# A change to a kernel

A Trainium2 kernel in Tile. Each change is traced through the code before it is run; then its result is given, and at the end why.

## The inputs

From the reference program:

~~~python
kernel_name = 'mk_sandwich_d1_jaxref_r8_52352d'
_drawn_inputs = setup_inputs
def setup_inputs(seed: int=0):
    np.random.seed(seed)
    _w = jnp.asarray
    def _L0_attn_setup():
        import jax, jax.numpy as jnp
        import numpy as np
        import math
        B, T, E = (2, 256, 256)
        G, QPG, D = (4, 4, 128)
        def sinusoidal_pe(t, d, dtype):
            pos = jnp.arange(t, dtype=jnp.float32)[:, None]
            i = jnp.arange(0, d, 2, dtype=jnp.float32)
            inv_freq = jnp.exp(-(jnp.log(10000.0) * i / d))
            ang = pos * inv_freq
            pe = jnp.zeros((t, d), dtype=jnp.float32)
            pe = pe.at[:, 0::2].set(jnp.sin(ang)).at[:, 1::2].set(jnp.cos(ang))
            return pe.astype(dtype)
        key = jax.random.key(seed)
        ks = jax.random.split(key, 6)
        s = lambda fan_in: 1.0 / math.sqrt(fan_in)
        return {'x': jax.random.normal(ks[0], (B, T, E), dtype=jnp.float32), 'wq': jax.random.uniform(ks[1], (E, G * QPG * D), jnp.float32, -s(E), s(E)), 'bq': jax.random.uniform(ks[2], (G * QPG * D,), jnp.float32, -s(E), s(E)), 'wkv': jax.random.uniform(ks[3], (E, 2 * G * D), jnp.float32, -s(E), s(E)), 'bkv': jax.random.uniform(ks[4], (2 * G * D,), jnp.float32, -s(E), s(E)), 'wo': jax.random.uniform(ks[5], (G * QPG * D, E), jnp.float32, -s(G * QPG * D), s(G * QPG * D))}
    _L0_attn_in = _L0_attn_setup()
    def _L0_ffn_setup():
        import jax, jax.numpy as jnp
        import numpy as np
        H = 256
        F = 176
        E = 64
        TOP_K = 6
        CAP = 64
        SCALE = 1.0
        F_SH = 2 * F
        B, S = (1, 256)
        key = jax.random.key(seed)
        ks = jax.random.split(key, 8)
        s = 0.02
        return {'hidden_states': jax.random.normal(ks[0], (B, S, H), jnp.float32), 'gate_w': jax.random.normal(ks[1], (E, H), jnp.float32) * s, 'w_gate': jax.random.normal(ks[2], (E, H, F), jnp.float32) * s, 'w_up': jax.random.normal(ks[3], (E, H, F), jnp.float32) * s, 'w_down': jax.random.normal(ks[4], (E, F, H), jnp.float32) * s, 'sh_gate': jax.random.normal(ks[5], (F_SH, H), jnp.float32) * s, 'sh_up': jax.random.normal(ks[6], (F_SH, H), jnp.float32) * s, 'sh_down': jax.random.normal(ks[7], (H, F_SH), jnp.float32) * s}
    _L0_ffn_in = _L0_ffn_setup()
    _d = {'L0_attn_x': _L0_attn_in['x'], 'L0_attn_wq': _L0_attn_in['wq'], 'L0_attn_bq': _L0_attn_in['bq'], 'L0_attn_wkv': _L0_attn_in['wkv'], 'L0_attn_bkv': _L0_attn_in['bkv'], 'L0_attn_wo': _L0_attn_in['wo'], 'L0_ffn_gate_w': _L0_ffn_in['gate_w'], 'L0_ffn_w_gate': _L0_ffn_in['w_gate'], 'L0_ffn_w_up': _L0_ffn_in['w_up'], 'L0_ffn_w_down': _L0_ffn_in['w_down'], 'L0_ffn_sh_gate': _L0_ffn_in['sh_gate'], 'L0_ffn_sh_up': _L0_ffn_in['sh_up'], 'L0_ffn_sh_down': _L0_ffn_in['sh_down']}
    _x0 = _d['L0_attn_x']
    _d['L0_attn_x'] = jax.random.normal(jax.random.fold_in(jax.random.key(seed), 1), (8, 512, 256), dtype=_x0.dtype)
    del _x0
    return _d
def setup_inputs(seed=0):
    import zlib
    import numpy as np
    out = dict(_drawn_inputs(seed))
    spreads = {}
    factors = {'L0_attn_bq': 2.822,
     'L0_ffn_gate_w': 3.506,
     'L0_ffn_w_gate': 2.861,
     'L0_ffn_w_up': 2.748,
     'L0_ffn_w_down': 2.758}
    for name, (base, spread) in spreads.items():
        noise = np.random.default_rng([zlib.crc32(name.encode()), seed]).standard_normal(out[name].shape)
        drawn = base * np.exp(spread * noise) if base else spread * noise
        out[name] = jnp.asarray(drawn.astype(out[name].dtype))
    for name, factor in factors.items():
        out[name] = (out[name] * factor).astype(out[name].dtype)
    return out
~~~

## The kernel

This version passes the check below. Parts that the changes do not touch are left out, as marked.

~~~python
import itertools
import math
from contextlib import ExitStack
import concourse.bass as bass
import concourse.tile as tile
from concourse import mybir
from concourse._compat import with_exitstack
from concourse.bass import ds, ts
from concourse.masks import make_identity
F32 = mybir.dt.float32
U32 = mybir.dt.uint32
I32 = mybir.dt.int32
# ... lines 13 to 16 left out
P = 128
B, T, E = 8, 512, 256
NT = B * T
NI = T // P
BS = 32
HALF = P // 2
NB = 5
NC = E // P
G, QPG, D = 4, 4, 128
NH = G * QPG
NX, F, TOPK, CAP = 64, 176, 6, 64
FC = F // 2
NM = NX // 2
FSH = 2 * F
SH_CHUNKS = [(0, 128), (128, 128), (256, 96)]
EPS = 1e-5
NEG = -3.0e38
BIG = 3.0e38
ROW = E + NX
WARM = 14
EARLY = 5
ET_ROWS = EARLY * T
# ... lines 39 to 44 stand in the diff
    nc = tc.nc
    PSUM = bass.MemoryType.PSUM
    const = ctx.enter_context(tc.tile_pool(name="const", bufs=1))
    dram = ctx.enter_context(tc.tile_pool(name="dram", bufs=1, space=bass.MemoryType.DRAM))
    small = ctx.enter_context(tc.tile_pool(name="small", bufs=4))
    ps_s = ctx.enter_context(tc.tile_pool(name="ps_s", bufs=3, space=PSUM))
    ps_m = ctx.enter_context(tc.tile_pool(name="ps_m", bufs=3, space=PSUM))
    ps_o = ctx.enter_context(tc.tile_pool(name="ps_o", bufs=1, space=PSUM))
    ex_d = [dram.tile([P, QPG, NB * HALF], F32, tag=f"ex{n}_d", name=f"ex{n}_d") for n in range(2)]
    exr_d = [dram.tile([P, NI, NC * NI * BS], F32, tag=f"exr{n}_d", name=f"exr{n}_d") for n in range(2)]
    x1_d = dram.tile([NT, E], F32, tag="x1_d", name="x1_d")
    xg_d = dram.tile([ET_ROWS + 1, ROW], F32, tag="xg_d", name="xg_d")
# ... lines 57 to 62 stand in the diff
    make_identity(nc, ident)
    mhalf = const.tile([P, NI], F32, tag="mhalf", name="mhalf")
    nc.gpsimd.memset(mhalf, -0.5)
    mhalf_abs = const.tile([P, NI], F32, tag="mhalf_abs", name="mhalf_abs")
    nc.gpsimd.memset(mhalf_abs, 0.5)
    def norm_scales(tiles, name, order=range(NI)):
        n = len(tiles)
        st = small.tile([P, n, 6], F32, tag="st", name=f"st_{name}")
        for i in order:
            nc.vector.bn_stats(st[:, i, :], tiles[i])
# ... lines 73 to 90 left out
    def rows_of(d, first):
        return d[first : first + T, :].rearrange("(i p) e -> p i e", p=P)
    def normalize(dst, src, mv, rs, i):
        nc.vector.tensor_scalar(dst, src, mv[:, i, 0:1], rs[:, i : i + 1], ALU.subtract, ALU.mult)
    def on_act(dst, src):
        nc.scalar.copy(dst, src)
    def on_dve(dst, src):
        nc.vector.tensor_copy(dst, src)
    def transpose_rows(dst, rows, name):
        for c in range(NC):
            pt = ps_s.tile([P, T], F32, tag="s", name=f"pt_{name}_{c}")
            for i in range(NI):
                nc.tensor.transpose(pt[:, ts(i, P)], rows[:, i, ts(c, P)], ident)
            (on_act, on_dve)[c](dst[:, c, :], pt)
    readings, next_rows = [], []
    def exchange_rows(dst, rows, blocks, ex):
# ... lines 107 to 109 left out
        for a in range(NI):
            nc.sync.dma_start(out=ex[:, a, :].rearrange("(k s) f -> s k f", s=BS),
                              in_=blocks[ts(a, BS)].rearrange("s k c i t -> s k (c i t)"))
        readings.append(lambda: nc.sync.dma_start(out=dst().rearrange("p a c i t -> p (a c i t)"),
                                                  in_=ex.rearrange("p a f -> p (a f)")))
    def in_order(xt, c):
        return xt[:, c, :] if len(xt.shape) == 3 else xt[:, :, c, :, :].rearrange("p a i t -> p i a t")
    def as_taken(out, xt):
        return out if len(xt.shape) == 3 else out.rearrange("p (i a t) -> p i a t", i=NI, a=NI)
    with ExitStack() as part:
        def pool(name, bufs):
            return part.enter_context(tc.tile_pool(name=name, bufs=bufs))
        wpool = pool("weights", 1)
        p1 = pool("p1", 1)
        p2 = pool("p2", 2)
# ... lines 125 to 128 left out
        def load(ap, shape, name):
            t = wpool.tile(shape, F32, tag=name, name=name)
            nc.sync.dma_start(out=t, in_=ap)
            return t
        def load_x(b):
            t = p2.tile([P, NI, E], F32, tag="x", name=f"x_{b}")
            rows = x[ts(b, T), :].rearrange("(i p) e -> p i e", p=P)
# ... lines 136 to 144 left out
            nc.tensor.matmul(warm[:, :P], lhsT=ident, rhs=ident, start=True, stop=True)
        wkv_sb = wpool.tile([P, NC, G, 2, D], F32, tag="wkv_sb", name="wkv_sb")
        for c in range(NC):
            (nc.sync, nc.scalar)[c].dma_start(out=wkv_sb[:, c], in_=wkv[ts(c, P), :].rearrange("p (g k d) -> p g k d", g=G, k=2))
        wq_first = wpool.tile([P, NC, QPG * D], F32, tag="wq_sb0", name="wq_sb0")
        nc.scalar.dma_start(out=wq_first, in_=wq[:, : QPG * D].rearrange("(c p) n -> p c n", p=P))
        bk_sb = load(bk_t, [D, G], "bk_sb")
        bq_sb = load(bq_t, [D, NH], "bq_sb")
        pe_sb = load(pe_t, [D, T], "pe_sb")
# ... lines 154 to 160 stand in the diff
            nc.sync.dma_start(out=t[:, :, FSH:],
                              in_=gate_wt.rearrange("(c p) n -> p c n", p=P)[:, :, ts(half, NX // 2)])
        sd_sb = wpool.tile([P, len(SH_CHUNKS), E], F32, tag="sd_sb", name="sd_sb")
        for n, (f0, fw) in enumerate(SH_CHUNKS):
            nc.sync.dma_start(out=sd_sb[:fw, n, :], in_=sh_down_t[ds(f0, fw), :])
        mask = wpool.tile([P, T], F32, tag="mask", name="mask")
        nc.gpsimd.memset(mask, 0.0)
        for h in range(QPG):
            square = mask[ts(h, BS), T - BS :]
            nc.gpsimd.affine_select(out=square, in_=square, pattern=[[-1, BS]], compare_op=ALU.is_ge,
                                    fill=NEG, base=0, channel_multiplier=1)
        weighed = [wpool.tile([P, NB + 1, NI, 2, BS], F32, tag=f"e{at}", name=f"e{at}") for at in range(2)]
        identb = wpool.tile([P, P], BF16, tag="identb", name="identb")
        nc.vector.tensor_copy(identb, ident)
        sorting = p3.tile([P, 2 * (CAP + T // 2) + T // 2], F32, tag="wgu_late", name="sorting", bufs=1)
        keyrow = sorting[:, 2 * (CAP + T // 2) :]
        offs = wpool.tile([P, 1], F32, tag="offs", name="offs")
        own = wpool.tile([P, 1], F32, tag="own", name="own")
        ones = wpool.tile([P, P], BF16, tag="ones", name="ones")
        upto = wpool.tile([P, P], BF16, tag="upto", name="upto")
        places = wpool.tile([P, CAP], F32, tag="places", name="places")
        turn = wpool.tile([1, NM], F32, tag="turn", name="turn")
        def constants():
            for half in range(2):
                nc.gpsimd.iota(keyrow[ts(half, NX), :], pattern=[[-1, T // 2]], base=NT - half * (T // 2),
                               channel_multiplier=0, allow_small_or_imprecise_dtypes=True)
            for odd in range(2):
                nc.gpsimd.memset(offs[ts(odd, CAP), :], float(NT + odd * (ET_ROWS + CAP)))
                nc.gpsimd.iota(own[ts(odd, CAP), :], pattern=[[0, 1]], base=0, channel_multiplier=1,
# ... lines 190 to 200 left out
        def zeros():
            zero = p1.tile([P, ROW], F32, tag="hid", name="zero")
# ... lines 203 to 205 left out
            yield
            for r in range(ET_ROWS + CAP, 2 * (ET_ROWS + CAP), P):
                n = min(P, 2 * (ET_ROWS + CAP) - r)
                nc.sync.dma_start(out=y_d[r : r + n, :], in_=zero[:n, :E])
                yield
        NK = B * NH
        seqs = {}
        live = {}
        po = {}
        def prepare(b):
            s = seqs[b] = {"kt": {}, "v": {}}
# ... lines 217 to 220 left out
            def normal():
                mv, rs = s.pop("scales")
                s["xn"] = p1.tile([P, NI, E], F32, tag="xn", name=f"xn_{b}")
                for i in range(NI):
                    normalize(s["xn"][:, i, :], s["x"][:, i, :], mv, rs, i)
            def turn():
                if 0 < b <= EARLY + 1:
                    blocks = p1.tile([P, NI, NC, NI, BS], F32, tag="y", name=f"xb_a{b}")
                    def rows():
                        s["rows"] = p1.tile([P, NI, NC, NI, BS], F32, tag="y", name=f"xr_a{b}")
                        return s["rows"]
                    exchange_rows(rows, s["xn"], blocks, exr_d[0])
                    return
                s["xnt"] = p2.tile([P, NC, T], F32, tag="xnt", name=f"xnt_{b}")
                transpose_rows(s["xnt"], s["xn"], f"a{b}")
            def sort():
                s["xnt"] = p2.tile([P, NC, T], F32, tag="xnt", name=f"xnt_{b}")
                for c in range(NC):
                    nc.gpsimd.tensor_copy(as_taken(s["xnt"][:, c, :], s["rows"]), in_order(s["rows"], c))
            yield rows
            yield scales
            yield normal
            yield turn
            if 0 < b <= EARLY + 1:
                yield sort
        def keys(b, g):
            s = seqs[b]
            pk = bank([P, T], f"pk_{b}_{g}")
            for c in range(NC):
                nc.tensor.matmul(pk, lhsT=wkv_sb[:, c, g, 0, :], rhs=s["xnt"][:, c, :], start=c == 0, stop=c == NC - 1)
            kt = s["kt"][g] = p2.tile([D, T], F32, tag="kt", name=f"kt_{b}_{g}")
# ... lines 252 to 262 left out
        def group_step(k):
            b, n = divmod(k, NH)
            g, step = n // QPG + 1, n % QPG
# ... lines 266 to 279 left out
        def queries(k):
            half, pair = divmod(k, 2)
# ... lines 282 to 307 left out
        def sides_of(t, c):
            tiles = t[:, c, :].rearrange("p (u v) -> p u v", v=P)
# ... lines 310 to 322 left out
        def product(out, factor, first=False, last=False):
            nc.tensor.matmul(out, lhsT=factor[0], rhs=factor[1], start=first, stop=last, skip_group_check=True)
        def ask(k):
            group, pair = k // QPG + 1, k % QPG // 2
# ... lines 327 to 346 left out
            tiles = pe_sb.rearrange("d (u v) -> d u v", v=P)
# ... lines 348 to 368 left out
        def ask_fourth(k):
            l = asked[k]
            product(l["back"][:, 1], l["f"][4], last=True)
        def answer_fourth(k):
            l = asked.pop(k)
            total(l, 1, 0, l["back"][:, 1])
        by_rows = {}
        def rows_at(k):
            flat = p2.tile([P, NB * 2 * P], F32, tag="rows", name=f"by_rows_{k}")
            nc.gpsimd.memset(flat, 0.0)
            by_rows[k], first = [], 0
            for n, _ in units_of(k)[3]:
                w = key_blocks(n) * P
                by_rows[k].append(flat[:, first : first + 2 * w].rearrange("p (r c t) -> p r c t", r=2, t=BS))
                first += 2 * w
# ... lines 384 to 387 left out
        def blocks_of(k, q):
# ... lines 389 to 391 left out
            first = NI * (end - key_blocks(row // 2))
            return weighed[k % 2].rearrange("p j a r t -> p (j a) r t")[:, first : first + row + 1, r, :]
        def scores(k, q):
            b, g, m, _ = units_of(k)
# ... lines 396 to 401 left out
            psc = ps_s.tile([P, T], F32, tag="s", name=f"psc_{k}_{q}")
            nc.tensor.matmul(psc[:, :w], lhsT=halves[k // 2][:, at, :, :].rearrange("d h t -> d (h t)"),
                             rhs=seqs[b]["kt"][g][:, :w], start=True, stop=True)
            e = blocks_of(k, q)
            nc.vector.tensor_tensor_reduce(
                out=e, in0=psc[:, :w].rearrange("p (c t) -> p c t", t=BS),
                in1=mask[:, T - w :].rearrange("p (c t) -> p c t", t=BS), scale=-1.0 / math.sqrt(D), scalar=BIG,
# ... lines 409 to 411 left out
        def weigh(k):
# ... lines 413 to 415 left out
            engine = nc.gpsimd if k < NK - 1 else nc.vector
# ... lines 417 to 419 left out
        def placed(k):
            first = 0
            for n, end in units_of(k)[3]:
                count = key_blocks(n)
                yield n, end, first, count
                first += count
        def turned(k):
            eb = p2.tile([P, NI, NB, 2, BS], F32, tag="eb", name=f"eb_{k}")
            for _, end, first, count in placed(k):
                nc.vector.transpose(eb[:, :, first : first + count, :, :].rearrange("p a j r t -> p j a r t"),
                                    weighed[k % 2][:, end - count : end, :, :, :])
            ex = ex_d[k % 2]
            for h in range(QPG):
                nc.sync.dma_start(out=ex[:, h, :].rearrange("(a s) f -> s a f", s=BS),
                                  in_=eb[ts(h, BS)].rearrange("s a j r t -> s a (j r t)"))
            while readings:
                readings.pop()()
            l = live[k]
            l["et"] = p2.tile([P, QPG, NB, HALF], F32, tag="et", name=f"et_{k}")
            nc.sync.dma_start(out=l["et"].rearrange("s h j f -> s (h j f)"), in_=ex.rearrange("p h f -> p (h f)"))
            while next_rows:
                next_rows.pop()()
        def turned_at_once(k, evictions=(on_act, on_dve) * 2):
            l = live[k]
            et = l["et"] = p2.tile([P, QPG, NB, HALF], F32, tag="et", name=f"et_{k}")
            rows = et.rearrange("p h j (r t) -> p (j r) h t", t=BS)
            terms = [by_rows[k][u][:, r, ts(j, NI), :].rearrange("p c t -> p (c t)")
                     for u, (_, _, _, count) in enumerate(placed(k)) for j in range(count) for r in range(2)]
            for n in range(0, len(terms), NI):
                some = terms[n : n + NI]
                pt = ps_s.tile([P, NI, QPG, BS], F32, tag="s", name=f"pe_{k}_{n}")
                for at, e in enumerate(some):
                    nc.tensor.transpose(pt[:, at, :, :].rearrange("p h t -> p (h t)"), e, ident)
                evictions[n // NI](rows[:, n : n + len(some), :, :], pt[:, : len(some), :, :])
        def mix(k):
            b, g, m, _ = units_of(k)
            et = live.pop(k)["et"]
            pav = [bank([P, QPG, 2, HALF], f"pav_{k}")] * 2
            if k == NK - 1:
                pav[1] = bank([P, QPG, 2, HALF], f"pav_{k}_1")
            for n, _, first, count in placed(k):
                for j in range(count):
# ... lines 462 to 472 stand in the diff
                    nc.scalar.activation(ao, pav[n // NI][:, :, n % 2, :], AF.Identity, bias=bias)
        results = {}
        def tiles_at(j):
            return (1, 2) if j % 2 else (0, 3)
        def project(j, i):
# ... lines 478 to 498 stand in the diff
        def best(dst, src):
            for r in range(0, CAP, 8):
                nc.vector.max(dst[:, r : r + 8], src)
                if r + 8 < CAP:
                    nc.vector.match_replace(out=src, in_to_replace=dst[:, r : r + 8], in_values=src,
                                            imm_value=0.0)
                yield
        def route(b, xg, l):
            lg = l.pop("lg")
            pg = bank([P, NI, NX], f"pg_{b}")
            for i in range(NI):
                nc.tensor.transpose(pg[:, i, :], lg[:, ts(i, P)], ident[:NX, :NX])
            most = small.tile([P, NI], F32, tag="most", name=f"most_{b}")
            nc.vector.tensor_reduce(most, pg, AX.X, ALU.max, negate=True)
            sc = p1.tile([P, NI, NX], F32, tag="sc", name=f"sc_{b}")
# ... lines 514 to 517 left out
            yield
# ... lines 519 to 521 left out
            left = p1.tile([P, NI, NX], F32, tag="sc", name=f"left_{b}")
# ... lines 523 to 526 left out
            yield
# ... lines 528 to 531 left out
            chosen = p1.tile([P, NI, NX], BF16, tag="chosen", name=f"chosen_{b}")
            nc.vector.tensor_scalar(chosen, left, 0.0, None, ALU.is_lt)
            if b >= EARLY:
                yield
                pp = bank([P, NI + 1, NX], f"pp_{b}")
                for i in range(NI + 1):
                    terms = [(ones, j) for j in range(i)] + [(upto, i)] * (i < NI)
                    for n, (w, j) in enumerate(terms):
# ... lines 540 to 542 left out
                at = table["places"] = p1.tile([P, NI, NX], F32, tag="sc", name=f"places_{b}")
                nc.vector.tensor_add(at, pp[:, :NI, :], base.unsqueeze(1).to_broadcast([P, NI, NX]))
                nc.vector.tensor_mul(at, at, chosen)
                if b + 1 < B:
                    table["base"] = p1.tile([P, NX], F32, tag="base", name=f"base_{b + 1}", bufs=2)
# ... lines 548 to 550 left out
                yield
                return
            nc.sync.dma_start(out=rows_of(xg_d, b * T), in_=xg[:, :, :ROW])
            yield
            pc = bank([P, 2, P], f"pc_{b}")
            for j in range(NI):
                nc.tensor.matmul(pc[ts(j // 2, NX), j % 2, :], lhsT=chosen[:, j, :], rhs=identb,
# ... lines 558 to 562 left out
            nc.vector.scalar_tensor_tensor(now[:, CAP:], keyrow, float(-b * T), pc.rearrange("p j t -> p (j t)"),
                                           ALU.add, ALU.mult)
            keyed[0] = keys_at(b + 1)
            yield
            yield from best(keyed[0][:, :CAP], now)
        def tables():
            room = p2.tile([P, T], F32, tag="gt", name="tables", bufs=1)
# ... lines 570 to 575 left out
            first = room[:NX, 2 * CAP : 3 * CAP]
            yield
            for n, _ in enumerate(best(first, both)):
                if n % 2:
                    yield
            pk = bank([P, NM], "pslot")
            cols = ident[:NX, :NX].rearrange("p (m k) -> p k m", k=2)
            for odd in range(2):
                nc.tensor.matmul(pk[ts(odd, CAP), :], lhsT=first, rhs=cols[:, odd, :], start=True, stop=True)
# ... lines 585 to 593 left out
        def free_slots():
            first, both = table["first"], table["room"][:NX, : 2 * CAP]
# ... lines 596 to 697 left out
        def marks(m, scores, places_, name, pool, tag):
            at = small.tile([P, 2, NI, 2], F32, tag="at", name=f"at_{name}")
# ... lines 700 to 702 left out
            shape = [P, NI, 2, CAP]
# ... lines 704 to 716 left out
        def turn_scores(marked, name, pool, tag, bufs=None):
# ... lines 718 to 723 left out
        def experts():
# ... lines 725 to 727 left out
            for m in range(NM + 5):
# ... lines 729 to 744 left out
                yield
        def output(b, y, x1):
# ... lines 747 to 750 left out
            yield
# ... lines 752 to 755 left out
            yield
            nc.sync.dma_start(out=rows_of(out, b * T), in_=x1)
            yield
        def finish(b, tags):
            ys = [q.tile([P, NI, E], F32, tag=tag, name=f"y{n}_{b}") for n, (q, tag) in enumerate(tags[:2])]
            for k in range(2):
                nc.scalar.dma_start(out=ys[k], in_=rows_of(y_d, k * (ET_ROWS + CAP) + b * T))
                yield
# ... lines 764 to 766 left out
            yield
            yield from output(b, ys[0], x1)
# ... lines 769 to 772 left out
        def shared(b, xt2, l, tags="mmmmmm"):
            hid = p1.tile([P, len(SH_CHUNKS), T], F32, tag="hid", name=f"hid_{b}")
            tags, todo = iter(tags), {}
            def part(py, n, tiles=range(NI)):
                fw = SH_CHUNKS[n][1]
                for i in tiles:
                    nc.tensor.matmul(py[i // 2][:, i % 2, :], lhsT=hid[:fw, n, ts(i, P)], rhs=sd_sb[:fw, n, :],
                                     start=n == 2 and i % 2 == 0, stop=False, skip_group_check=True)
            def late(py):
                l["y"] = p1.tile([P, NI, E], F32, tag="y", name=f"y_{b}")
                for i in range(NI):
                    nc.tensor.matmul(py[i // 2][:, i % 2, :], lhsT=l["gt"][:, ts(i, P)], rhs=l["dd"], start=False,
                                     stop=True, skip_group_check=True)
                    if i % 2:
                        on_act(l["y"][:, i - 1 : i + 1, :], py[i // 2])
                nc.sync.dma_start(out=rows_of(ly_d, b * T - ET_ROWS), in_=l["y"])
            l |= {"late": late, "part": part, "hidden": lambda n: todo.pop(n)()}
            for n, (f0, fw) in reversed(list(enumerate(SH_CHUNKS))):
                mw = min(P, fw + NX // 2)
                pgu = []
                for w_sb, name in ((sg_sb, "psg"), (su_sb, "psu")):
                    tag = next(tags)
                    pp = (bank([P, T], f"{name}_{b}_{n}") if tag == "m" else
                          ps_s.tile([P, T], F32, tag=tag, name=f"{name}_{b}_{n}"))
                    for c in range(NC):
                        nc.tensor.matmul(as_taken(pp[:mw, :], xt2), lhsT=w_sb[:, c, ds(f0, mw)], rhs=in_order(xt2, c),
                                         start=c == 0, stop=c == NC - 1)
                    pgu.append(pp)
                gs = (p2.tile([P, T], F32, tag="qt", name=f"gs_{b}_{n}") if b == B - 2 and n == 0 else
                      p2.tile([P, T], F32, tag="gs", name=f"gs_{b}_{n}", bufs=1))
                if b < B - 1:
                    nc.scalar.activation(gs[:fw, :], pgu[0][:fw, :], AF.Tanh, scale=0.5)
                if fw < P:
                    l["lg"] = p1.tile([NX, T], F32, tag="y", name=f"lg_{b}")
                    on_act(l["lg"][: NX // 2, :], pgu[0][fw:, :])
                    on_act(l["lg"][NX // 2 :, :], pgu[1][fw:, :])
                if b == B - 1:
# ... lines 810 to 814 left out
                yield
                if b != B - 2 or n == 2:
                    todo.pop(n)()
                    yield
            if b >= B - 2:
                return
            def products(i, py, first, last):
                for n, (f0, fw) in enumerate(SH_CHUNKS):
                    nc.tensor.matmul(py, lhsT=hid[:fw, n, ts(i, P)], rhs=sd_sb[:fw, n, :], start=first and n == 0,
                                     stop=last and n == len(SH_CHUNKS) - 1, skip_group_check=True)
            y = l["y"] = p1.tile([P, NI, E], F32, tag="y", name=f"y_{b}")
            for n in range(2):
                py = bank([P, 2, E], f"py_{b}_{n}")
                for k in range(2):
                    i = 2 * n + k
                    products(i, py[:, k, :], k == 0, b < EARLY)
                    if b >= EARLY:
                        nc.tensor.matmul(py[:, k, :], lhsT=l["gt"][:, ts(i, P)], rhs=l["dd"], start=False, stop=True,
                                         skip_group_check=True)
                on_act(y[:, ts(n, 2), :], py)
            yield
# ... lines 836 to 844 stand in the diff
            def scales(src, name):
                l["scales"] = norm_scales(tiles_of(src), f"{name}{b}")
            def residual_sums():
                mv, rs = l.pop("scales")
                shift = shifts(mv, rs, f"o{b}") if b < EARLY else None
                for i in range(NI):
                    if b < EARLY:
                        scale_on_act(l["o"][:, i, :], l["o"][:, i, :], rs, shift, i)
                    else:
                        normalize(l["o"][:, i, :], l["o"][:, i, :], mv, rs, i)
                for i in range(NI):
                    nc.gpsimd.tensor_add(xt[:, i, :], xt[:, i, :], l["o"][:, i, :])
            def store():
                (nc.scalar if b < EARLY else nc.sync).dma_start(out=rows_of(x1_d, b * T), in_=xt)
            def rows():
                mv, rs = l.pop("scales")
                l["xg"] = p1.tile([P, NI, ROW], F32, tag="xg", name=f"xg_{b}")
                shift = shifts(mv, rs, f"f{b}") if b < EARLY else None
                for i in range(NI):
                    if b < EARLY and i % 2:
                        scale_on_act(l["xg"][:, i, :E], xt[:, i, :], rs, shift, i)
                    else:
                        normalize(l["xg"][:, i, :E], xt[:, i, :], mv, rs, i)
            def turn():
                if b < EARLY - 1:
                    l["xt2"] = p1.tile([P, NI, NC, NI, BS], F32, tag="xt2", name=f"xt2_{b}")
                    blocks = p1.tile([P, NI, NC, NI, BS], F32, tag="xn", name=f"xb_f{b}")
                    exchange_rows(lambda: l["xt2"], l["xg"], blocks, exr_d[1])
                    return
                l["xt2"] = p1.tile([P, NC, T], F32, tag="xt2", name=f"xt2_{b}")
                transpose_rows(l["xt2"], l["xg"], f"f{b}")
            def gate():
                l["r"] = route(b, l["xg"], l)
                next(l["r"])
            def shared_gate():
                l["f"] = shared(b, l["xt2"], l, "mmmmss" if b == B - 2 else "msmsms")
                next(l["f"])
            def go(which, n=1):
                return lambda: [next(l[which]) for _ in range(n)]
            steps = {
                "2D": copies, "3M": lambda: scales(l["o"], "o"), "4A": residual_sums,
                "5M": lambda: scales(xt, "f"), "5B": store, "6A": rows,
                "6M": turn, "7A": shared_gate, "7B": go("f"), "8A": gate,
                "8D": go("r"), "9D": go("r"),
            }
            def choice_behind(steps):
                choose, then = steps.pop("8D"), steps.get("9A", lambda: None)
                return steps | {"9A": lambda: (choose(), then())}
            if b == B - 2:
                steps["6D"] = steps.pop("6M")
            if b < B - 2:
                steps |= {"9A": go("f"), "9B": go("f"), "11A": go("f"), "11B": go("f")}
            if b < EARLY:
                steps |= {"10A": go("r"), "10D": go("r", 2),
                          "11D": go("r", 2), "12A": go("f"), "12D": go("r", 2), "13A": go("f"), "13D": go("r", 2)}
                steps["7M"], steps["7D"] = steps.pop("7A"), steps.pop("7B")
                if b == EARLY - 1:
                    steps["6D"] = steps.pop("6M")
                    return choice_behind(steps)
                steps = choice_behind(steps)
                return {
                    f"{int(at[:-1]) + (int(at[:-1]) > 6)}{at[-1]}": step for at, step in steps.items()}
            def mark():
                l["marks"] = marks(table["m"], l["xg"][:, :, E:ROW], table["places"], b, p1, "y")
            def gather_rows():
                gather("late", [(l["xg"], l["marks"][0])])
                l["gt"] = turn_scores(l.pop("marks")[1], b, *((p1, "xn") if b == EARLY else (p2, "gt", 1)))
            def begin_output():
                x1 = residual(b, p1, "xn") if b == EARLY else xt
                l["out"] = output(b, l["y"], x1)
                next(l["out"])
# ... lines 916 to 918 left out
            steps = choice_behind(steps) | {
                "10A": go("r"), "10B": mark, "10D": gather_rows, "11D": lambda: gate_up("late"),
                "12A": lambda: gate_up_hidden("late"), "12D": lambda: turn_hidden("late"), "13A": down_late,
            }
            if b < B - 2:
                return steps | {"13B": go("f"), "13D": lambda: [next(l["f"]), begin_output()],
                                "14B": go("out"), "15A": go("out")}
            steps["l"] = l
            steps["shared"], steps["output"] = go("f"), lambda: next(l["out"]) if "out" in l else begin_output()
            return steps
        def last_part(before):
            b, xt, sums = B - 1, seqs[B - 1]["x"], po.pop(B - 1)
# ... lines 931 to 933 left out
            mv, rs = norm_scales([sums[i // 2][:, i % 2, :] for i in range(NI)], f"o{b}", (3, 2, 0, 1))
            next(other["f"])
            xt2 = p2.tile([P, NC, T], F32, tag="rows", name=f"xt2_{b}")
# ... lines 937 to 947 left out
            xg = p1.tile([P, NI, ROW], F32, tag="xg", name=f"xg_{b}")
            for i in range(NI):
                if i % 2:
                    scale_on_act(xg[:, i, :E], xt[:, i, :], rs, fshift, i)
                else:
                    normalize(xg[:, i, :E], xt[:, i, :], mv, rs, i)
            other["hidden"](1)
            transpose_rows(xt2, xg, f"f{b}")
            for i in range(NI):
                nc.gpsimd.tensor_scalar(xt[:, i, :], xt[:, i, :], shift[:, i : i + 1], 1.0, ALU.add, ALU.mult)
            other["part"](py6, 0)
            f = shared(b, xt2, l, "msmsms")
            next(f)
            other["part"](py6, 1)
            r = route(b, xg, l)
            next(r)
            other["late"](py6)
            next(r)
            next(r)
            next(f)
            next(f)
            next(r)
            marked = marks(table["m"], xg[:, :, E:ROW], table["places"], b, p2, "xnt")
            next(f)
            next(f)
            gather("late", [(xg, marked[0])])
            gt = turn_scores(marked[1], b, p2, "kt")
            gate_up("late")
            output6()
            py = l["py"] = [ps_o.tile([P, 2, E], F32, tag=f"o{n}", name=f"py_{b}_{n}") for n in range(2)]
            l["part"](py, 2)
            l["part"](py, 1)
            gate_up_hidden("late")
            next(f)
            output6()
            turn_hidden("late")
            l["part"](py, 0, (0, 1))
            output6()
            down("late")
            l["part"](py, 0, (2, 3))
            for i in range(NI):
                nc.tensor.matmul(py[i // 2][:, i % 2, :], lhsT=gt[:, ts(i, P)], rhs=pairs["late"]["dd"],
                                 start=False, stop=True, skip_group_check=True)
            return py, xt
        def last_output(py, x1):
            b = B - 1
# ... lines 994 to 1007 left out
            y = p2.tile([P, NI, E], F32, tag="xnt", name=f"y_{b}")
# ... lines 1009 to 1020 left out
        def finish_early():
            rows = [finish(b, EARLY_TAGS + [[(p1, "xn"), (p2, "xnt")][b % 2]]) for b in range(EARLY)]
            def at(n, mixed):
                for b, first in reversed(list(enumerate(FINISHED_AT))):
                    if first <= n <= first + 3 if mixed else n in (first, first + 2):
                        next(rows[b])
            return at
        units = list(prepare(0))
        assert len(units) == 4
        for u in units[:2]:
            u()
        constants()
        for u in units[2:]:
            u()
        keys(0, 0)
        queries(0)
# ... lines 1037 to 1043 stand in the diff
        def side(s, place):
            behind.pop(f"{s}{place}", lambda: None)()
        for k in range(NK):
            b, s = divmod(k, NH)
            active = k >= EARLY * NH + 14
            if k == NK - 5:
                rows_at(NK - 2)
                rows_at(NK - 1)
            scores(k, 3)
            scores(k, 2)
# ... lines 1054 to 1059 stand in the diff
                next(routed, None)
            scores(k, 1)
            scores(k, 0)
            if in_pairs(k - 1):
                answer(k - 1)
            if in_pairs(k - 2):
                answer_fourth(k - 2)
            quiet = in_pairs(k) and not (b and s in ((10, 12) if b < EARLY else (12,)))
            if quiet:
                projections(k)
                ask(k)
            if k == NK - 1:
                projections(k)
                turned_at_once(k - 1, (on_dve,) * NI)
# ... lines 1074 to 1079 stand in the diff
            if k < NK - 1 and not quiet:
                projections(k)
            side(s, "B")
            asked_for = {2: (4, 5), 3: (6,), 4: (7,)}.get(k, (k + 2,) if JOINED_TO * QPG <= k + 2 < NK else ())
            if active and s == 3:
                for q in asked_for:
                    queries(q)
                asked_for = ()
            if active and not finishing:
                next(routed, None)
            if s == 9 and b <= EARLY + 1:
                next(ahead)()
            for q in asked_for:
                queries(q)
            if in_pairs(k):
                if not quiet:
                    ask(k)
                ask_sum(k)
            if in_pairs(k - 1):
                ask_rest(k - 1)
            if finishing:
                finish_at(k - finishing, True)
            side(s, "M")
# ... lines 1103 to 1108 stand in the diff
                ask_fourth(k - 1)
            if b <= EARLY and s == 8:
                next(ahead)()
            if active and not finishing:
                next(routed, None)
            for _ in range((0, 0, 1, 1, 1, 1, 0, 0, 0, 0, 0, 0, 2, 2, 2, 2, 2, 2, 2, 2, 2, 1, 1)[k] if k < NH + 7 else 0):
                next(zeroing, None)
            if k in (1, 4, 7, 10):
                join_heads({1: 2, 4: 3, 7: 0, 10: 1}[k])
            if k == 2 or s == 11 and b < EARLY:
                join_rows(b + 1 if s == 11 else 0)
            if k == FIRST_FREE:
                work = table["work"]
                table["rest"] = nc.values_load(work[0:1, 0:1], min_val=0, max_val=NM - 1)
                table["m"] = nc.values_load(work[0:1, 1:2], (ET.DVE, ET.SP), min_val=0, max_val=NM - 1)
                pairs["late"] = {"m": table["m"], "wgu_at": {"tag": "wgu_late", "bufs": 1},
                                 "wd_at": {"tag": "wd_late", "bufs": 1}}
                load_gate_up("late")
            if k == FIRST_FREE + 2:
# ... lines 1128 to 1133 stand in the diff
            if s in ((6, 8, 9) if b == EARLY + 1 else (10,) if b <= EARLY else ()):
                next(ahead)()
            if k not in (2, 3):
                group_step(k)
            twice = active and k > EARLY * NH + NH
            if twice and not finishing:
                next(routed, None)
            if finishing:
                finish_at(k - finishing, False)
            if active and not finishing and "all" in pairs:
                finish_at, finishing = finish_early(), k
        mix(NK - 2)
        for i in tiles_at(NK // 2 - 2):
            project(NK // 2 - 2, i)
        turned_at_once(NK - 1)
        mix(NK - 1)
        for i in reversed(tiles_at(NK // 2 - 1)):
            project(NK // 2 - 1, i)
        sums, *last = last_part(behind)
        order.close()
        with tc.For_i(0, table["rest"], 1) as n:
# ... lines 1155 to 1159 left out
            for b in range(EARLY, B):
                q, tag = [(p1, "hid"), (wpool, "e0"), (wpool, "e1")][b - EARLY]
                xg = q.tile([P, NI, LROW], F32, tag=tag, name=f"rest_xg_{b}")
                nc.sync.dma_start(out=xg, in_=rows_of(lxg_d, b * T - ET_ROWS))
                q, tag = [(p1, "y"), (p2, "x"), (p1, "xt2")][b - EARLY]
                mark, marked = marks(m, xg[:, :, E:ROW], xg[:, :, ROW:], f"rest_{b}", q, tag)
                parts.append((xg, mark))
                gts.append(turn_scores(marked, f"rest_{b}", p2, *(("kt",) if b > EARLY else ("gt", 1))))
# ... lines 1168 to 1172 left out
            for i in range(NI):
                nc.tensor.matmul(sums[i // 2][:, i % 2, :], lhsT=gts[-1][:, ts(i, P)], rhs=pairs["late"]["dd"],
                                 start=False, stop=True, skip_group_check=True)
            for b in range(EARLY, B - 1):
                y = p2.tile([P, NI, E], F32, tag="xnt", name=f"rest_y_{b}")
                nc.sync.dma_start(out=y, in_=rows_of(ly_d, b * T - ET_ROWS))
                for i in range(NI):
                    py = bank([P, E], f"rest_py_{b}_{i}")
                    nc.tensor.matmul(py, lhsT=gts[b - EARLY][:, ts(i, P)], rhs=pairs["late"]["dd"], start=True, stop=True)
                    nc.vector.tensor_add(y[:, i, :], y[:, i, :], py)
                nc.sync.dma_start(out=rows_of(ly_d, b * T - ET_ROWS), in_=y)
                for _ in output(b, y, residual(b, p1, "xn")):
                    pass
        with tc.manual_schedule(engines={ET.PE, ET.DVE, ET.Activation, ET.Pool, ET.SP}):
            last_output(sums, *last)
def _positions():
    import numpy as np
    f = np.float32
    inv = np.exp(-(np.log(f(10000.0)) * np.arange(0, D, 2, dtype=f) / f(D))).astype(f)
    ang = np.arange(T, dtype=f)[:, None] * inv
    pe = np.zeros((T, D), f)
    pe[:, 0::2], pe[:, 1::2] = np.sin(ang), np.cos(ang)
    return pe.T
def kernel(**inputs):
# ... lines 1197 to 1200 left out
    bkv = a["L0_attn_bkv"].reshape(G, 2, D)
    ins = {
        "x": a["L0_attn_x"].reshape(NT, E),
        "wq": a["L0_attn_wq"],
        "bq_t": a["L0_attn_bq"].reshape(NH, D).T,
        "wkv": a["L0_attn_wkv"],
        "bk_t": bkv[:, 0].T,
        "bv": bkv[:, 1].reshape(G * D),
        "wo": a["L0_attn_wo"],
# ... lines 1210 to 1220 left out
    for name, v in ins.items():
        v = np.ascontiguousarray(v)
        arrays[f"in_{name}"] = v
        args.append(nc.dram_tensor(f"in_{name}", v.shape, mybir.dt.from_np(v.dtype), kind="ExternalInput").ap())
# ... lines 1225 to 1229 left out
~~~

## The check

Each version is built for the chip and then run in the instruction-level simulator with its race detector on. The run must end, and the outputs must be finite and agree with the reference within bounds. A version can fail by a data race, a semaphore race, a deadlock, NaN or inf, wrong values, a read of memory that it has not written, or a refusal by the build. The simulator fills memory that was never written with NaN and refuses most reads of bytes that still belong to an earlier tile. Tile gives a tile its slot at its first write; tiles of one tag take their slots in the order in which the code first writes them, while other ready work may be reordered; a deadlock over slots is found when the kernel is built.

## Change 1, to the kernel above

~~~diff
--- before.py
+++ after.py
@@ -39,6 +39,7 @@
 LROW = ROW + NX
 TH = T // 2
 JOINED_FROM, JOINED_TO = 2, (EARLY + 1) * G
+CROSSED = range(1, B - 1)
 @with_exitstack
 def sandwich_kernel(ctx, tc, x, wq, bq_t, wkv, bk_t, bv, wo, gate_wt, w_gate, w_up, w_down,
                     sh_gate_t, sh_up_t, sh_down_t, pe_t, out):
@@ -57,6 +58,8 @@
     y_d = dram.tile([2 * (ET_ROWS + CAP), E], F32, tag="y_d", name="y_d")
     lxg_d = dram.tile([NT - ET_ROWS, LROW], F32, tag="lxg_d", name="lxg_d")
     ly_d = dram.tile([NT - ET_ROWS, E], F32, tag="ly_d", name="ly_d")
+    ws_d = [dram.tile([P, 3, 2, P], F32, tag=f"ws{g}_d", name=f"ws{g}_d") for g in range(G)]
+    wc_d = [dram.tile([P, 4, 2, P], F32, tag=f"wc{g}_d", name=f"wc{g}_d") for g in range(G)]
     def bank(shape, name):
         return ps_m.tile(shape, F32, tag="m", name=name)
     ident = const.tile([P, P], F32, tag="ident", name="ident")
@@ -154,7 +157,12 @@
         bv_sb = load(bv.rearrange("(g d) -> d g", d=D), [D, G], "bv_sb")
         wq_sb = [wq_first] + [load(wq[:, ts(g, QPG * D)].rearrange("(c p) n -> p c n", p=P), [P, NC, QPG * D],
                                    f"wq_sb{g}") for g in range(1, G)]
-        wo_sb = load(wo.rearrange("(h d) e -> d h e", d=D), [D, NH, E], "wo_sb")
+        whole = {}
+        def load_whole(n):
+            t = whole[n] = wpool.tile([D, QPG, E], F32, tag="wc", name=f"wo_{n}")
+            nc.scalar.dma_start(out=t, in_=wo.rearrange("(h d) e -> d h e", d=D)[:, ts(n % G, QPG), :])
+        load_whole(0)
+        partial = wpool.tile([P, 2, 7, P], F32, tag="partial", name="partial")
         sg_sb, su_sb = [wpool.tile([P, NC, FSH + NX // 2], F32, tag=name, name=name) for name in ("sg_sb", "su_sb")]
         for half, (t, w) in enumerate(((sg_sb, sh_gate_t), (su_sb, sh_up_t))):
             nc.sync.dma_start(out=t[:, :, :FSH], in_=w.rearrange("(c p) n -> p c n", p=P))
@@ -462,11 +470,11 @@
                     nc.tensor.matmul(pav[n // NI][:, :, n % 2, :], lhsT=seqs[b]["v"][g][:, j, :], rhs=et[:, :, first + j, :],
                                      start=j == 0, stop=j == count - 1, skip_group_check=True)
             if k % 2 == 0:
-                results[k // 2] = {i: p2.tile([D, QPG, P], F32, tag="ao", name=f"ao_{k}_{i}", bufs=3)
-                                   for i in tiles_at(k // 2)}
+                tag = "ac" if b == B - 1 and k % 4 else "ao"
+                results[k // 2] = p2.tile([D, 2, QPG, P], F32, tag=tag, name=f"ao_{k}", bufs=1)
             bias = bv_sb[:, g : g + 1]
             for n, _, _, _ in placed(k):
-                ao = results[k // 2][n // 2][:, :, ts(n % 2, HALF)]
+                ao = results[k // 2][:, tiles_at(k // 2).index(n // 2), :, ts(n % 2, HALF)]
                 if k == NK - 1 and n < NI:
                     nc.vector.tensor_scalar_add(ao, pav[n // NI][:, :, n % 2, :], bias)
                 else:
@@ -478,21 +486,112 @@
             b, n = divmod(j, 2 * G)
             if n == 0 and i == 0:
                 po[b] = [ps_o.tile([P, 2, E], F32, tag=f"o{n}", name=f"po_{b}_{n}") for n in range(2)]
-            ao = results[j].pop(i)
+            ao = results[j][:, tiles_at(j).index(i)]
             for h in range(QPG):
-                nc.tensor.matmul(po[b][i // 2][:, i % 2, :], lhsT=ao[:, h, :], rhs=wo_sb[:, n // 2 * QPG + h, :],
+                nc.tensor.matmul(po[b][i // 2][:, i % 2, :], lhsT=ao[:, h, :], rhs=whole[j // 2][:, h, :],
                                  start=n == 0 and h == 0, stop=n // 2 == G - 1 and h == QPG - 1, skip_group_check=True)
-        def projections(k):
+        crossed, outs, sets = {}, {}, {}
+        def blocks_of_whole(t):
+            return t.rearrange("d (n k) (u e) -> d k u n e", k=2, u=2)
+        def make_sets(g):
+            w = blocks_of_whole(whole[g])
+            t = p1.tile([P, 4, 2, P], F32, tag="xt2", name=f"sets_{g}")
+            for k in range(2):
+                nc.scalar.dma_start(out=ws_d[g][:, k], in_=w[:, k, 0])
+            nc.scalar.dma_start(out=wc_d[g][:, 0], in_=w[:, 1, 1])
+            nc.gpsimd.tensor_sub(t[:, 0], w[:, 0, 1], w[:, 0, 0])
+            nc.gpsimd.tensor_sub(t[:, 1], w[:, 1, 1], t[:, 0])
+            yield
+            nc.gpsimd.tensor_sub(t[:, 2], w[:, 1, 1], w[:, 0, 1])
+            nc.gpsimd.tensor_sub(t[:, 3], w[:, 1, 0], t[:, 1])
+            yield
+            nc.scalar.dma_start(out=wc_d[g][:, 1:], in_=t[:, :3])
+            nc.scalar.dma_start(out=ws_d[g][:, 2], in_=t[:, 3])
+            yield
+        def load_set(n, d, name):
+            t = wpool.tile(list(d[0].shape), F32, tag=name, name=f"{name}_{n}")
+            nc.scalar.dma_start(out=t.rearrange("p k n e -> p (k n e)"), in_=d[n % G].rearrange("p k n e -> p (k n e)"))
+            sets.setdefault(n, {})[name] = t
+        def sides_of_results(j):
+            (x11, x12), (x21, x22) = [[results[j][:, u].rearrange("d (n k) q -> d k n q", k=2)[:, k] for k in range(2)]
+                                      for u in range(2)]
+            return x11, x12, x21, x22
+        def cross(j):
+            x11, x12, x21, x22 = sides_of_results(j)
+            t = crossed[j] = p2.tile([D, 4, 2, P], F32, tag="ac", name=f"crossed_{j}", bufs=1)
+            nc.gpsimd.tensor_add(t[:, 1], x21, x22)
+            nc.gpsimd.tensor_sub(t[:, 2], t[:, 1], x11)
+            nc.gpsimd.tensor_sub(t[:, 3], x11, x21)
+            nc.gpsimd.tensor_sub(t[:, 0], x12, t[:, 2])
+        def multiply(j, factors, name, tag):
+            bank_ = ps_o.tile([P, len(factors[0]), P], F32, tag=tag, name=f"{name}_{j}")
+            for pair in range(2):
+                for n, (a, w) in enumerate(factors[pair]):
+                    nc.tensor.matmul(bank_[:, n, :], lhsT=a, rhs=w, start=pair == 0 and n == 0,
+                                     stop=pair == 1 and n == len(factors[0]) - 1, skip_group_check=True)
+            return bank_
+        def straight(j):
+            x11, x12, _, x22 = sides_of_results(j)
+            w = sets[j // 2]["ws"]
+            po[j, 0] = multiply(j, [[(x[:, n], w[:, k, n]) for k, x in enumerate((x11, x12, x22))] for n in range(2)],
+                                "ps", "o0")
+        def across(j):
+            w, t = sets[j // 2]["wc"], crossed.pop(j)
+            po[j, 1] = multiply(j, [[(t[:, k, n], w[:, k, n]) for k in range(4)] for n in range(2)], "pc", "o1")
+        def add_up(j, part):
+            b, n = divmod(j, 2 * G)
+            sums, bank_ = partial[:, n % 2, (0, 3)[part] : (3, 7)[part], :], po.pop((j, part))
+            if n < 2:
+                on_act(sums, bank_)
+            else:
+                nc.vector.tensor_add(sums, bank_, sums)
+        def combine(b, odd):
+            t = partial[:, odd]
+            if not odd:
+                outs[b] = p1.tile([P, NI, E], F32, tag="xn", name=f"o_{b}")
+            first, second = [outs[b][:, i, :].rearrange("p (u e) -> p u e", u=2) for i in tiles_at(odd)]
+            nc.gpsimd.tensor_add(first[:, 0], t[:, 0], t[:, 1])
+            nc.gpsimd.tensor_add(t[:, 5], t[:, 0], t[:, 5])
+            nc.gpsimd.tensor_add(t[:, 6], t[:, 5], t[:, 6])
+            nc.gpsimd.tensor_add(t[:, 3], t[:, 4], t[:, 3])
+            nc.gpsimd.tensor_add(second, t[:, 2:5:2], t[:, 6:7].to_broadcast([P, 2, P]))
+            nc.gpsimd.tensor_add(first[:, 1], t[:, 5], t[:, 3])
+        def projected(k):
             j, odd = divmod(k, 2)
             j -= 2
+            b, n = divmod(j, 2 * G)
+            return j, odd, b, n, n == 2 * G - 1
+        def projections(k):
+            j, odd, b, n, last = projected(k)
             if j < 0:
                 return
-            if j % (2 * G) == 2 * G - 1:
-                tiles = () if odd else tiles_at(j)
-            else:
-                tiles = tiles_at(j)[odd : odd + 1]
-            for i in tiles:
-                project(j, i)
+            if b not in CROSSED:
+                for i in () if odd else tiles_at(j):
+                    project(j, i)
+            elif not odd:
+                straight(j)
+            elif not last:
+                across(j)
+        def projections_before(k):
+            j, odd, b, n, last = projected(k)
+            if b in CROSSED and not odd:
+                cross(j)
+        def projections_behind(k):
+            j, odd, b, n, last = projected(k)
+            if b in CROSSED:
+                if not odd:
+                    add_up(j, 0)
+                elif not last:
+                    add_up(j, 1)
+                if last and not odd:
+                    across(j)
+        def projections_end(k):
+            j, odd, b, n, last = projected(k)
+            if b in CROSSED:
+                if last and not odd:
+                    add_up(j, 1)
+                if n == 2 * G - 2 and odd:
+                    combine(b, 0)
         keyed = [None]
         def keys_at(b):
             return sorting[:, ts(b % 2, CAP + T // 2)]
@@ -836,9 +935,13 @@
             nc.sync.dma_start(out=rows_of(y_d, b * T) if b < EARLY else rows_of(ly_d, b * T - ET_ROWS), in_=y)
             yield
         def feed_forward(b):
-            xt, sums = seqs[b]["x"], po.pop(b)
+            xt, sums = seqs[b]["x"], po.pop(b, None)
             l = {}
             def copies():
+                if b in CROSSED:
+                    combine(b, 1)
+                    l["o"] = outs.pop(b)
+                    return
                 l["o"] = p1.tile([P, NI, E], F32, tag="xn", name=f"o_{b}")
                 for n in range(2):
                     nc.scalar.copy(l["o"][:, ts(n, 2), :], sums[n])
@@ -1037,7 +1140,13 @@
         queries(1)
         values(0, 0, 0)
         values(0, 0, 1)
-        behind, ahead = {}, iter(())
+        behind, ahead, making = {}, iter(()), iter(())
+        def load_sets(k):
+            n, step = divmod(k, NI)
+            if step == 3 and (n // G) in CROSSED:
+                load_set(n, ws_d, "ws")
+            if step == 0 and n and (n - 1) // G in CROSSED:
+                load_set(n - 1, wc_d, "wc")
         routed, zeroing = experts(), zeros()
         twice, finishing = False, 0
         FIRST_FREE = (EARLY + 1) * NH + 6
@@ -1054,6 +1163,7 @@
             if s == 6 and b <= EARLY:
                 ahead = prepare(b + 1)
                 next_rows.append(next(ahead))
+            projections_before(k)
             if 0 <= k - 1 < NK - 2:
                 turned(k - 1)
             if twice and not finishing:
@@ -1074,6 +1184,7 @@
             if k < 2:
                 queries(k + 2)
             weigh(k)
+            load_sets(k)
             if b <= EARLY and s == 7:
                 next(ahead)()
             side(s, "A")
@@ -1103,6 +1214,7 @@
             if k == 2:
                 group_step(2)
                 group_step(3)
+            projections_behind(k)
             if k >= 2:
                 mix(k - 2)
             if in_pairs(k - 1):
@@ -1128,6 +1240,12 @@
                 load_down("late")
             if s == 2 and b:
                 behind = feed_forward(b - 1)
+            projections_end(k)
+            if k % NI == 0 and 1 <= k // NI <= G:
+                making = make_sets(k // NI - 1)
+            next(making, None)
+            if k % NI == 2 and k // NI and k // NH not in CROSSED:
+                load_whole(k // NI)
             side(s, "D")
             if s == 6 and b == EARLY + 1:
                 ahead = prepare(b + 1)
~~~

### Trace

1. Hunks in order.
- `CROSSED = range(1, B - 1)`, that is batches 1..6.
- DRAM tiles `ws{g}_d` and `wc{g}_d`, four of each.
- `wo_sb` goes. In come `whole` (wpool tag `wc`), `partial` [P,2,7,P], and sets under tags `ws` and `wc`.
- `results` becomes one tile per j, tag `ao` or `ac`, `bufs=1`.
- New: `make_sets`, `cross`, `straight`, `across`, `add_up`, `combine`. `projections` is rewritten over PSUM tags `o0` and `o1`.
- `copies` takes `outs` (p1 tag `xn`).
- The loop gains calls before, behind and at its end, plus `load_sets`, `make_sets` and `load_whole`.

2. Is the algebra right? Name the blocks of `w` b11, b12, b21, b22.
- `make_sets` gives t0=b12-b11, t1=b22-t0, t2=b22-b12, t3=b21-t1.
- `ws` = (b11, b21, t3) and `wc` = (b22, t0, t1, t2).
- `cross` gives S1=x21+x22, S2=S1-x11, S3=x11-x21, S4=x12-S2.
- Sums 0..2 are x11·b11, x12·b21, x22·t3. Sums 3..6 are S4·b22, S1·t0, S2·t1, S3·t2.
- `combine`: C11 = s0+s1; U2 = s0+s5; U3 = U2+s6; `second` = (s2+U3, s4+U3); C12 = U2+(s4+s3).
- Expanding C21 = x11b11 + x22(b21-t1) + S2t1 + S3t2, with S2=x21+x22-x11: the x11 terms are b11-t1+t2 = b11-(b22-b12+b11)+(b22-b12) = 0; x22 leaves b21; x21 leaves t1-t2 = b11. That is correct.
- The minus sign of the usual form is absorbed by t3. The others follow Winograd's form.

3. Do the splits match? The heads of a group are `(n k)` in both `blocks_of_whole` and `sides_of_results`, so index k of x meets k of w, and n is summed by `for pair in range(2)`. u of x selects `tiles_at(j)[u]`, and `combine` writes `tiles_at(odd)` with odd = n%2 = j%2, because 2G=8 is even. Matmul shapes are [128,128] by [128,128].

4. PSUM flags in `multiply`: the first matmul alone has start. It clears the bank's bits; the other two or three column ranges overwrite in pair 0 and add in pair 1. The Trainium skill's PSUM page states just this idiom for disjoint columns. The outputs take 1536 and 2048 bytes, at most one bank. `tensor_add(sums, bank_, sums)` has one PSUM input, and no Pool instruction here touches PSUM.

5. `project` for batch 7: j=56 issues tiles 0 then 3, each with start, in different banks. j=57 issues tiles 1 and 2 without start, onto cleared bits. `po[b]` is created at i==0, which is first in (0,3). Batch 0 is the same.

6. `results` with one buffer: is it overwritten before its reads are written in the code?
- j is complete after `mix(2j+1)` at iteration 2j+3. At k=2j+4, `cross(j)` and `straight(j)`, or both `project` calls, come before `mix(2j+2)`, the first write of j+1.
- Tag `ac`: crossed 54 is made at k=112 and read at 113. Crossed 55 is made at 114 and read at 114 in `projections_behind`.
- results[57] (k=114, 114%4=2) is first written by `mix(114)` at iteration 116. results[61] is projected at 126, and results[63] is first written by `mix(126)` after the loop.
- No cycle appears.

7. `whole` in slot `wc`.
- whole[0] is read by j=0 (k=4), j=1 (k=6) and by `make_sets(0)` at k=4 and 5. `load_whole(1)` is at the end of k=6.
- whole[3] is loaded at 14, projected at 16 and 18, and read by `make_sets(3)` at 16 and 17. The third stage at 18 reads only `t`.
- The first `wc` set loads at k=20, and `across(8)` uses it at 21.
- The last set, 27, loads at 112 and is used at 113 and 114. `load_whole(28)` follows `projections_behind` in iteration 114 and is used at 116.
- whole[30] is last used at 126, then whole[31] loads. Each user names the right set through `j // 2`.

8. `ws`: set 4 loads at k=19 and is used at 20 and 22; set 5 loads at 23. The last, 27, loads at 111 and is used at 112 and 114. ws_d[0] was written by k=6. ws_d[3] is written at 16 to 18 and first read at k=31. Both are pool tiles, so dependencies are tracked; the reload does not rely on queue order. Every column 0..2 of `ws` and 0..3 of `wc` is written.

9. `partial` and banks.
- Batch 1: j=8 at k=20 puts ACT copies in [0:3]; j=8 at 21 fills [3:7]. j=9 is at 22 and 23, and later groups add.
- n=6 finishes at k=33 behind, then `combine(1, 0)` runs at that end. n=7: part 0 behind at 34, `across` behind, part 1 at the end, then `side(s, "D")` calls `combine(b, 1)`.
- Slots 3, 5 and 6, changed by `combine`, are rewritten for batch 2 from k=37 by copies.
- `po[0]` is copied at 18 "2D" before `straight(8)` takes o0 at 20. `add_up(55, 1)` at 114 precedes `po[7]` at 116.

10. Scratch `xt2`: `make_sets` uses it at k=4..18, and feed_forward(0) first allocates it in its shifted `turn` after s=6 of batch 1. Size is 4·2·128=1024 elements on both sides.

11. `xn` is now first written at s=1 instead of s=2. Could another `xn` tile be first written between the two `combine` calls? The printed step tables put `xn` uses at s of 6 and above, ending by 15. `finish` uses `xn` on even batches at times given by `FINISHED_AT`, which is left out, as is the pace of `experts`. No printed line shows an interleaving at k=113 to 114.

12. Space per partition: removed are `wo_sb` 16384 and three `ao` of 2048, in all 22528. Added are `wc` 4096, `ws` 3072, `partial` 7168, `ao` 4096 and `ac` 4096, in all 22528. No growth.

13. First calls: for k<4, `projected` gives j=-2 or -1, and divmod gives b=-1, outside CROSSED; `projections` returns. `po.pop(b, None)` covers the integer keys absent for batches 1..6. `t[:, 2:5:2]` is a constant-step slice with two entries, a legal pattern for Pool. The broadcast source steps 0.

14. Rounding: seven fp32 products with a few extra adds enlarge the error slightly. A changed expert choice near a tie is a small risk.

15. Weighing: no certain fault was found. The riskiest new access is the single-slot `wc` shared by weights and sets; it is closed by `load_whole` standing after `projections_behind`, and by `load_sets` at step 0 following the last `across` at 4n-1. What remains is the unseen timing of `xn` in `finish` and expert flips by rounding. The forecast is that it passes.

Verdict before the run: it passes the check (chance of passing: 77 in 100).

### Result

The version passed the check. It also gave the right result on a Trainium2 chip.

## Why change 1 passed

A near version deadlocked:

~~~text
DeadlockException: Deadlock detected!
Tile wo_1_478 (needed by I-479, InstDMACopy from kernel.py::163) is waiting for a slot of tag 'wc' of pool 'weights' (bufs=1); all of that tag's slots are held by wo_0_151.
Tile psc_5_0_585 (needed by I-586, InstMatmult from kernel.py::411) is waiting for a slot of tag 's' of pool 'ps_s' (bufs=3); all of that tag's slots are held by psc_5_1_581, psc_5_2_568, psc_5_3_564.
If the tiles on a line above must be live at the same time, raise bufs= for their tag or give some of them another tag.
  line 1345, in kernel: with tile.TileContext(nc) as tc:
~~~

From that version to this one:

~~~diff
--- before.py
+++ after.py
@@ -497,13 +497,12 @@
             w = blocks_of_whole(whole[g])
             t = p1.tile([P, 4, 2, P], F32, tag="xt2", name=f"sets_{g}")
-            nc.gpsimd.tensor_sub(t[:, 0], w[:, 0, 1], w[:, 0, 0])
-            nc.gpsimd.tensor_sub(t[:, 1], w[:, 1, 1], t[:, 0])
-            yield
-            nc.gpsimd.tensor_sub(t[:, 2], w[:, 1, 1], w[:, 0, 1])
-            nc.gpsimd.tensor_sub(t[:, 3], w[:, 1, 0], t[:, 1])
-            yield
             for k in range(2):
                 nc.scalar.dma_start(out=ws_d[g][:, k], in_=w[:, k, 0])
             nc.scalar.dma_start(out=wc_d[g][:, 0], in_=w[:, 1, 1])
+            nc.gpsimd.tensor_sub(t[:, 0], w[:, 0, 1], w[:, 0, 0])
+            nc.gpsimd.tensor_sub(t[:, 1], w[:, 1, 1], t[:, 0])
+            yield
+            nc.gpsimd.tensor_sub(t[:, 2], w[:, 1, 1], w[:, 0, 1])
+            nc.gpsimd.tensor_sub(t[:, 3], w[:, 1, 0], t[:, 1])
             yield
             nc.scalar.dma_start(out=wc_d[g][:, 1:], in_=t[:, :3])
@@ -1243,9 +1242,9 @@
                 behind = feed_forward(b - 1)
             projections_end(k)
-            if k % NI == 3 and (k // NI + 1) // G not in CROSSED and k // NI + 1 < NK // NI:
-                load_whole(k // NI + 1)
             if k % NI == 0 and 1 <= k // NI <= G:
                 making = make_sets(k // NI - 1)
             next(making, None)
+            if k % NI == 2 and k // NI and k // NH not in CROSSED:
+                load_whole(k // NI)
             side(s, "D")
             if s == 6 and b == EARLY + 1:
~~~

The weight tag `wc` has one buffer, so `whole[n+1]` gets its slot only when every reader of `whole[n]` is done. The rule, from the message and Tile's slot handling, is that a slot's next first write must stand after the old tile's last reader, or at least must not block that reader.

Here `load_whole(1)` runs at the end of k=6, under `if k % NI == 2 and k // NI`. By then `project` of j=0 (k=4) and j=1 (k=6), and the reads in `make_sets(0)` (k=4 and 5), are written.

The near version had `k % NI == 3`, so wo_1 was loaded at k=3, before all of those. Its message says wo_1_478, for I-479 (InstDMACopy), waits on `wc`, held by wo_0_151. That DMA is issued through `nc.scalar`. Behind it on that queue likely stand the `nc.scalar.activation(ao, ...)` copies of `mix(2)` and `mix(3)` that `project` of j=1 needs, and the `ws_d`/`wc_d` DMAs from wo_0, which the near version issued only at k=6. Each is a reader of wo_0 or feeds one, so the wait closes a cycle. The psc_5_0 wait at k=5 is likely downstream of the stalled ACT.

The near version's `make_sets` order alone, with the later load, is not run.

The trace in hindsight. Step 7 decided it: it listed whole[0]'s readers at k=4, 5 and 6 and put `load_whole(1)` at the end of k=6. Its recount holds through whole[31].

Step 10 is false in "its shifted `turn` after s=6": only keys above 6 are shifted, so `"6M"` stays at s=6 of batch 1, k=22, still behind k=18.

Step 11 rested on left-out `FINISHED_AT` and `experts`, and step 14 was a guess about rounding. The pass settles both for the checked inputs, and the chip result was right too.

To carry over. When resident weights become reloads into a one-buffer tag, list every reader of the old tile and check that the reload stands after the last one in the code, above all when the reload's DMA shares a queue with work that feeds those readers.
